# A change to a kernel

A Trainium2 kernel in raw Bass. Each change is traced through the code before it is run; then its result is given, and at the end why.

## The inputs

From the reference program:

~~~python
kernel_name = 'mk_macaron_d1_jaxref_r8_1e8380'
~~~

The reference program's inputs, by name, type and shape:

~~~text
L0_attn_x: float32 [32, 256, 128]
L0_attn_in_w1: float32 [512, 128]
L0_attn_conv_w1: float32 [256, 1, 4]
L0_attn_conv_b1: float32 [256]
L0_attn_xp_w1: float32 [40, 256]
L0_attn_dtp_w1: float32 [256, 8]
L0_attn_dtp_b1: float32 [256]
L0_attn_A_log1: float32 [256, 16]
L0_attn_Dvec1: float32 [256]
L0_attn_out_w1: float32 [128, 256]
L0_attn_in_w2: float32 [512, 128]
L0_attn_conv_w2: float32 [256, 1, 4]
L0_attn_conv_b2: float32 [256]
L0_attn_xp_w2: float32 [40, 256]
L0_attn_dtp_w2: float32 [256, 8]
L0_attn_dtp_b2: float32 [256]
L0_attn_A_log2: float32 [256, 16]
L0_attn_Dvec2: float32 [256]
L0_attn_out_w2: float32 [128, 256]
L0_ffn_gate_w: float32 [8, 128]
L0_ffn_wg: float32 [8, 512, 128]
L0_ffn_wu: float32 [8, 512, 128]
L0_ffn_wd: float32 [8, 128, 512]
~~~

## The kernel

This version passes the check below. Parts that the changes do not touch are left out, as marked.

~~~python
from contextlib import ExitStack
import concourse.bass as bass
from concourse import mybir
F32 = mybir.dt.float32
F32R = mybir.dt.float32r
I32 = mybir.dt.int32
U32 = mybir.dt.uint32
ALU = mybir.AluOpType
ACT = mybir.ActivationFunctionType
AX_X = mybir.AxisListType.X
P = 128
DMA = 16
# ... lines 13 to 36 stand in the diff
    return (u + whole) * len(POOL_UNITS) + sum(m < part for m in POOL_UNITS)
def on_pool(n):
    return n % NSTATE in POOL_UNITS
def on_turn(n):
    return n % NSTATE in TURNED_UNITS
# ... lines 42 to 47 stand in the diff
    return (u + whole) * len(mine) + sum(m < part for m in mine)
def decays_before(u, n):
    return u * NSTATE + n - pool_before(u, n)
def done(steps, name, turn):
    return turn * len(steps) + steps.index(name) + 1
def wait(eng, sem, value):
    if isinstance(value, int) and value <= 0:
        return
    eng.wait_ge(sem, value)
def macaron_kernel(nc, x, gateT, wgT, wuT, wdT, inT, xpT, dtpT, chan, outT, ident, tri, e_rank,
                   e_reset, tile_rank, dest, pad, out):
    T, D = x.shape
    L = 256
    NT = T // P
    NP = T // (2 * L)
    E = gateT.shape[1]
    I = wgT.shape[1] // E
    IC = I // P
    DI = inT.shape[2] // 2
    C = DI // P
    NS = 16
    RK = dtpT.shape[1]
    KW = 4
    BC = 2 * NS
    LOW = 2 * BC
    ROWS = LOW + BC + RK
    S = 2
    W = S * L
    G = 4
# ... lines 77 to 82 left out
    CONV, CB, DTB, DSK, ALOG = 0, 4, 5, 6, 7
    xn_rows = nc.dram_tensor("token_rows", [T, D], F32, kind="Internal").ap()
    rows = nc.dram_tensor("state_rows", [2, 2 * NS, W], F32, kind="Internal").ap()
    yt = nc.dram_tensor("token_outputs", [2 * T + 4 * TP, D], F32, kind="Internal").ap()
    with ExitStack() as ctx:
        def sb(name, shape, dt=F32):
            return ctx.enter_context(nc.sbuf_tensor(name, shape, dt))
        def sem(name):
            return ctx.enter_context(nc.semaphore(name))
        X = sb("X", [P, NT, D])
# ... lines 93 to 98 left out
        dtp_sb = sb("dtp_sb", [ROWS, 2, DI])
        dtp_parts = [sb(f"dtp_{k}", [ROWS, 2, DI], F32R) for k in ("high", "low")]
        out_sb = sb("out_sb", [P, 2, C, D])
        ch = sb("ch", [P, 2, C, ALOG + NS])
        negA = sb("negA", [P, 2, C, NS])
        id_sb = sb("id_sb", [P, P])
# ... lines 105 to 132 left out
        R = 4
        CW = C * W
        BUF = R * (3 * CW + W) + 3 * CW
        buf = sb("buf", [P, BUF])
        PARTS = 2 * TP + 2 * TP + 4 * I + 4 * I
        with nc.sbuf_tensor("parts", [P, PARTS], F32R) as parts:
            pass
        over = sb("over", [P, (R + 1) * CW])
# ... lines 141 to 175 left out
        duT = wd_sb[:, Y_BUFS * G * 2:, :].rearrange("p (q c) d -> p q (c d)", c=C)
# ... lines 177 to 185 left out
        prod = carve(rest, 2 * CW).rearrange("p (b w) -> p b w", b=2)
        Bs = carve(rest + 2 * CW, 2 * W).rearrange("p (b w) -> p b w", b=2)
        tmp = over[:, R * CW:(R + 1) * CW]
        xnT = carve(rest + 3 * CW, 2 * W).rearrange("p (b s t) -> p b s t", b=2, s=S)
# ... lines 190 to 193 left out
        BCs = [sb(f"BCs{r}", [ROWS, W], F32R) for r in (0, 1)]
        bc_out = sb("bc_out", [BC, W])
        BT = I1[:, :, :].rearrange("p r (q n) -> p r q n", n=NS)
        assert G * NS == NT
        scaled = sb("scaled", [P, 2, G, C * P])
        xc = [unit[0], unit[4]]
        zs = [unit[1], unit[5]]
        delta = [unit[2], unit[6]]
        du = [unit[3], unit[7]]
        pairs = [ctx.enter_context(nc.psum_tensor(f"bank{2 * i}_{2 * i + 1}", [P, 1024], F32)) for i in range(4)]
        bank = [pairs[i // 2][:, (i % 2) * 512:(i % 2 + 1) * 512] for i in range(8)]
# ... lines 205 to 208 left out
        def half_in(n, b):
            return 1 if b == (vector_before(0, n) - 1) % 2 else 0
# ... lines 211 to 224 left out
        def _(sp):
            for dst, src in [(id_sb[:, :], ident), (tri_sb[:, :], tri), (gate_sb[:, :], gateT),
                             (rank_sb[:, :], e_rank), (er_sb[:, :], e_reset), (tn_sb[:, :], tile_rank),
                             (dest_sb[:, :, :], dest)]:
                sp.dma_start(dst, src).then_inc(s["loaded_s"], DMA)
# ... lines 230 to 233 left out
            def store_tokens(m, g):
                sp.wait_ge(s["xn_done"], m * NG + g + 1)
                sp.wait_ge(s["xn_act"], m * NG + g + 1)
                sp.dma_start(xn_rows[g * G * P:(g + 1) * G * P, :].rearrange("(t p) d -> p t d", p=P),
# ... lines 238 to 240 left out
            sp.wait_ge(s["dtp_zeroed"], 1)
            for dst, src in [(in_sb[:, :, :], inT.rearrange("r p n -> p r n")),
                             (xp_sb[:, :, :, :], xpT.rearrange("r p c n -> p r c n")),
                             (dtp_sb[BC:BC + RK, :, :], dtpT.rearrange("r k n -> k r n")),
                             (dtp_sb[LOW + BC:, :, :], dtpT.rearrange("r k n -> k r n")),
# ... lines 246 to 251 stand in the diff
            def y_rows(g):
                return yt[bass.ds(g * (2 * G * P), 2 * G * P), :].rearrange("(t p k) d -> p t k d", p=P, k=2)
            outputs_there(0)
            def load_early(g):
                wait(sp, s["comb_done"], g - Y_BUFS + 1)
                sp.dma_start(y_pre[:, g % Y_BUFS, :, :, :], y_rows(g)).then_inc(s[f"y_pre{g % Y_BUFS}"], DMA)
            for g in range(MIDDLE):
                load_early(g)
            def store_rows(u, r):
                sp.wait_ge(s["bc_copied"], u + 1)
                sp.dma_start(rows[r, :, :], bc_out[:, :]).then_inc(s["bc_stored"], DMA)
            def fetch_C(u, r, n):
                if n == 0:
                    sp.wait_ge(s["bc_stored"], (u + 1) * DMA)
                    sp.sem_inc(s["fetch_turn"], 1)
                wait(sp, s["hC_ready"], u * NS + n + 1 - R)
# ... lines 268 to 277 stand in the diff
                    for n in range(NS):
                        if n + FETCH_C < NS:
                            fetch_C(u, r, n + FETCH_C)
                        elif not (last and r == 1):
                            fetch_C(u + 1, 1 - r, n + FETCH_C - NS)
                        if on_pool(n + FETCH_B):
                            if n + FETCH_B < NS:
                                fetch_B(u, r, n + FETCH_B)
# ... lines 286 to 301 left out
            sp.wait_ge(s["gated"], 2 * NP)
            sp.dma_start(wg_sb, wgT).then_inc(s["loaded_w"], DMA)
            sp.dma_start(wu_sb, wuT).then_inc(s["loaded_w"], DMA)
            sp.wait_ge(s["scaled_done"], turned_before(2 * NP, 0))
            sp.wait_ge(s["comb_done"], NG)
            sp.dma_start(wd_sb[:, :, :], wdT).then_inc(s["loaded_w"], DMA)
# ... lines 308 to 310 left out
            for g in range(NG + 3):
                if g < NG:
                    if g >= 4:
                        sp.wait_ge(s["comb_done"], NG + g - 3)
                    sp.dma_start(y_in[:, g % 4, :, :, :], y_rows(g)).then_inc(s[f"y_in{g % 4}"], DMA)
                if g >= 3:
                    h = g - 3
                    sp.wait_ge(s["comb_done"], NG + h + 1)
                    sp.dma_start(out[h * G * P:(h + 1) * G * P, :].rearrange("(t p) d -> p t d", p=P),
                                 X[:, h * G:(h + 1) * G, :]).then_inc(s["stored"], DMA)
            sp.wait_ge(s["stored"], NG * DMA)
        @block.gpsimd
        def _(pool):
            pool.memset(ones_sb[:, :], 1.0).then_inc(s["consts"], 1)
            pool.memset(half[:, :], -0.5).then_inc(s["consts"], 1)
            pool.memset(dtp_sb[:, :, :], 0.0).then_inc(s["dtp_zeroed"], 1)
            pool.dma_start(pad_sb[:, :], pad).then_inc(s["pad_in"], DMA)
            def moe(m):
# ... lines 329 to 333 left out
                for k in range(NBATCH):
                    pool.wait_ge(s["is_col"], m * NBATCH + k + 1)
                    wait(pool, s["hot_pe"], m * NBATCH + k - 1)
                    pool.tensor_tensor(hot_col[:, k % 2, 0:POOL_B, :], is_col[:, k % 2, 0:POOL_B, :],
                                       dest1[:, k * NB:k * NB + POOL_B].unsqueeze(2).broadcast_to([P, POOL_B, COLS]),
                                       ALU.mult).then_inc(s["hot_pool"], 1)
                def get_tokens(i):
                    wait(pool, s["turned_pe"], m * TILES + i - 3)
                    pool.sem_inc(s["out_turn"], 1)
# ... lines 343 to 347 left out
                def put_outputs(i):
                    pool.wait_ge(s["yo_act"], m * TILES + i + 1)
                    pool.sem_inc(s["out_turn"], 1)
# ... lines 351 to 365 left out
            def rstd(p):
                pool.wait_ge(s["dve_norm"], done(DVE_NORM, "aggr", p))
                pool.sem_inc(s["rstd_turn"], 1)
                pool.tensor_scalar(ve[:, G:2 * G], MV[:, :, 0], -1.0, None, ALU.mult)
                pool.tensor_scalar(ve[:, 0:G], MV[:, :, 1], EPS, None, ALU.add).then_inc(s["vareps_pre"], 1)
                pool.wait_ge(s["vareps_pre"], p + 1)
                pool.tensor_tensor(rs[:, 0:G], ve[:, 0:G], half[:, 0:G], ALU.pow).then_inc(s["rstd_pre"], 1)
                pool.wait_ge(s["rstd_pre"], p + 1)
# ... lines 374 to 390 stand in the diff
                N = u * NS + n
                b = n % R
                pool.wait_ge(s["scan_done1"], N + 1)
                pool.wait_ge(s[f"C_in{b}"], (u * (NS // R) + n // R + 1) * DMA)
                wait(pool, s["y_done"], N + 1 - R)
                pool.tensor_tensor(hC[:, b, :].rearrange("p (c w) -> p c w", c=C),
                                   hs[:, b, :].rearrange("p (c w) -> p c w", c=C),
                                   Cs[:, b, :].unsqueeze(1).broadcast_to([P, C, W]),
                                   ALU.mult).then_inc(s["hC_ready"], 1)
# ... lines 400 to 409 left out
            def size_times_input(p, r):
                pool.wait_ge(s["dve_pre"], done(DVE_PRE, f"delta{r}", p))
                pool.tensor_tensor(du[r], delta[r], xc[r], ALU.mult).then_inc(s["du_done"], 1)
# ... lines 413 to 420 left out
        def _(dve):
# ... lines 422 to 434 left out
            def moe(m):
                if m == 1:
                    dve.wait_ge(s["hC_ready"], 2 * NP * NS)
# ... lines 438 to 441 left out
                def stats(g):
# ... lines 443 to 445 left out
                def moments(j):
# ... lines 447 to 460 left out
                    V.tensor_scalar(ve[:, q], ve[:, q], EPS, None, ALU.add).then_inc(s["vareps_done"], 1)
# ... lines 462 to 472 left out
                for j in range(4):
                    if j < 3:
                        moments(j + 1)
                    if m == 1 and j == 0:
                        dve.wait_ge(s["res_done"], 2 * NP)
                    dve.wait_ge(s["rstd_done"], m * 4 + j + 1)
                    q = slice(j * NT // 4, (j + 1) * NT // 4)
                    V.scalar_tensor_tensor(out=shift_all[:, q], in0=mean[:, q], scalar=-1.0, in1=rs[:, q],
                                           op0=ALU.mult, op1=ALU.mult).then_inc(s["shift_all_done"], 1)
# ... lines 482 to 573 left out
                def hidden(i, b, h):
# ... lines 575 to 578 left out
                    V.tensor_tensor(hid[:, b, h * 2 * TP:(h + 1) * 2 * TP], sg[:, h, :], bank[2 + h][:, :],
                                    ALU.mult).then_inc(s["hid_dve"], 1)
# ... lines 581 to 598 left out
            def combine(m, g, rows):
                for k in range(2):
                    for t in range(G):
                        xt = X[:, bass.ds(g * G + t, 1), :].rearrange("p t d -> p (t d)")
                        ins = V.scalar_tensor_tensor(out=xt, in0=rows[:, t, k, :], scalar=wt[:, k, bass.ds(g * G + t, 1)],
                                                     in1=xt, op0=ALU.mult, op1=ALU.add)
                    ins.then_inc(s["comb_done" if k else "comb_first"], 1)
                    if k == 0:
                        dve.wait_ge(s["comb_first"], m * NG + g + 1)
            moe(0)
# ... lines 609 to 615 stand in the diff
                                          id_sb[:, :].unsqueeze(1).broadcast_to([P, KW, P]),
                                          ch[:, r, c, CONV:CONV + KW].unsqueeze(2).broadcast_to([P, KW, P]), ALU.mult)
            ins.then_inc(s["diag_ready"], 1)
# ... lines 619 to 632 left out
            V.tensor_scalar(negA[:, :, :, :], negA[:, :, :, :], -1.0, None, ALU.mult).then_inc(s["negA_done"], 1)
# ... lines 634 to 639 left out
            def layernorm(p):
                wait(dve, s["act_norm"], done(ACT_NORM, "xn", p - 1))
                dve.wait_ge(s["comb_done"], p + 1)
                dve.sem_inc(s["aggr_turn"], 1)
# ... lines 644 to 646 left out
                dve.wait_ge(s["dve_norm"], done(DVE_NORM, "stats", p))
                dve.sem_inc(s["aggr_turn"], 1)
# ... lines 649 to 651 left out
            def split_lo(p, r):
                dve.wait_ge(s["act_pre"], done(ACT_PRE, f"hi{r}", p))
                V.tensor_tensor(BCs[r][LOW:ROWS, :], bank[6][LOW:ROWS, :], BCs[r][LOW:ROWS, :].bitcast(F32),
# ... lines 655 to 661 stand in the diff
                for h in range(S):
                    ins = V.tensor_tensor(gat[:, h * W:(h + 1) * W], bank[4 + h], zs[r][:, h * W:(h + 1) * W], ALU.mult)
                ins.then_inc(s["gated"], 1)
            def product(p, r, n):
# ... lines 666 to 670 left out
                for c in range(C):
                    wait(dve, s[f"scan_done{c}"], N)
                    V.tensor_tensor(bank[c], du[r][:, c * W:(c + 1) * W], B_bank[vector_before(0, n) % 2], ALU.mult).then_inc(s["mul_done"], 1)
            def scan(p, r, n):
# ... lines 675 to 678 left out
                if on_pool(n):
                    turn = pool_before(u, n)
                    dve.wait_ge(s["pool_mul_done"], turn + 1)
                    for c in range(C):
                        dve.wait_ge(s[f"dP_ready{c}"], turn + 1)
# ... lines 684 to 690 stand in the diff
                for c in range(C):
                    w = slice(c * W, (c + 1) * W)
                    if on_turn(n):
                        dve.wait_ge(s[f"turned{c}"], turned_before(u, n) + 1)
# ... lines 695 to 698 left out
                    V.tensor_tensor_scan(hs[:, b, w], dA[:, b, c, :, :].rearrange("p s t -> p (s t)"),
                                         source, 0.0, ALU.mult, ALU.add).then_inc(s[f"scan_done{c}"], 1)
            def pair(p, first, last):
                for r in range(2):
                    u = p * 2 + r
                    pv, rv = (p, 1) if r == 0 else (p + 1, 0)
                    prep = not (last and r == 1)
# ... lines 706 to 739 left out
            dve.wait_ge(s["hC_ready"], 2 * NP * NS)
            dve.wait_ge(s["res_done"], 2 * NP - 1)
# ... lines 742 to 749 left out
        def _(act):
            A = nc.scalar
            def moe(m):
                def evacuate(g):
                    act.wait_ge(s["xt_done"], m * NG + g + 1)
                    wait(act, s["lT_pe"], m * NG + g - 1)
                    A.activation(xnTr[:, g % 2, :], bank[g % 2], ACT.Copy).then_inc(s["xnT_done"], 1)
                def normalise_rows(g):
# ... lines 758 to 760 left out
                    for t in range(ACT_TILES):
                        at = g * G + t
                        ins = A.activation(rowsN[:, g % 4, t, :], X[:, at, :], ACT.Identity,
                                           bias=shift_all[:, at:at + 1], scale=rs[:, at:at + 1])
                    ins.then_inc(s["xn_act"], 1)
                def copy_logitsT(q):
                    act.wait_ge(s["lT_pe"], (m * 4 + q + 1) * G)
                    wait(act, s["lback_pe"], m * 4 + q - 1)
                    A.activation(logitsT[:, q % 2, :], bank[4 + q % 2], ACT.Copy).then_inc(s["lT_act"], 1)
                def copy_logits(q):
                    act.wait_ge(s["lback_pe"], m * 4 + q + 1)
                    A.activation(LG[:, q * 4 * G:(q + 1) * 4 * G, :].rearrange("p (j t) e -> p j t e", j=4),
                                 bank[6].rearrange("p (t j e) -> p j t e", t=G, j=4)[:, :, :, 0:E],
                                 ACT.Copy).then_inc(s["logits_act"], 1)
                if m == 1:
                    act.wait_ge(s["res_done"], 2 * NP)
# ... lines 777 to 792 left out
                A.activation(SLf[:, 1, :], SLf[:, 0, :], ACT.Exp).then_inc(s["route_act"], 1)
# ... lines 794 to 802 left out
                def high_x(i, b):
                    act.wait_ge(s["turned_pe"], m * TILES + i + 1)
                    wait(act, s["up_pe"], 2 * (m * TILES + i) - 2)
                    A.activation(x_hi[:, b, :], bank[6][:, 0:TP], ACT.Copy).then_inc(s["xhi_act"], 1)
# ... lines 807 to 814 left out
                def silu(i, h):
# ... lines 816 to 818 left out
                    A.activation(sg[:, h, :], bank[h][:, :], ACT.Silu).then_inc(s["silu_act"], 1)
                def copy_out(i, q, k):
                    act.wait_ge(s["down_pe"], m * TILES + i + 1)
                    wait(act, s[f"st{q}"], (m * (TILES // 4) + k) * HT * DMA)
                    A.activation(yo[:, q, :, :], bank[7][:, 0:HT * D].rearrange("p (h d) -> p h d", h=HT),
                                 ACT.Copy).then_inc(s["yo_act"], 1)
# ... lines 825 to 839 left out
                four(0)
                with act.Fori(1, TILES // 4 - 1) as k:
                    four(k)
# ... lines 843 to 849 stand in the diff
                ins.then_inc(s["act_pre"], 1)
            def normalise(p):
                act.wait_ge(s["shift_pre"], p + 1)
                wait(act, s["xt_pre"], p)
                for t in range(G):
                    ins = A.activation(xn4[:, t, :], X[:, bass.ds(p * G + t, 1), :].rearrange("p t d -> p (t d)"),
                                       ACT.Identity, bias=shift[:, t:t + 1], scale=rs[:, t:t + 1])
                ins.then_inc(s["act_norm"], 1)
            def copy_gated(u):
                for h in range(2):
                    act.wait_ge(s["gT_pe"], 2 * u + h + 1)
                    A.activation(gat[:, h * W:(h + 1) * W], bank[6 + h], ACT.Copy).then_inc(s["gT_done"], 1)
            def normT(p):
                act.wait_ge(s["xt_pre"], p + 1)
                wait(act, s["pe_pre"], done(PE_PRE, "z1_1", p - 1))
                src = bank[7].rearrange("p (s t) -> p s t", s=S)
                A.activation(xnT[:, 0, :, :], src, ACT.Copy).then_inc(s["act_norm"], 1)
                A.activation(xnT[:, 1, :, ::-1], src, ACT.Copy).then_inc(s["act_norm"], 1)
            def silus(p, r, between):
                for c in range(C):
                    act.wait_ge(s["pe_pre"], done(PE_PRE, f"conv{c}_{r}", p))
                    step(A.activation(xc[r][:, c * W:(c + 1) * W], bank[6 + c], ACT.Silu, bias=ch[:, r, c, CB:CB + 1]))
                between()
                if not isinstance(p, int) or 2 * p + r >= 2:
                    act.wait_ge(s["gated"], 2 * p + r - 1)
                for c in range(C):
                    act.wait_ge(s["pe_pre"], done(PE_PRE, f"z{c}_{r}", p))
                    step(A.activation(zs[r][:, c * W:(c + 1) * W], bank[6 + c], ACT.Silu))
# ... lines 878 to 898 stand in the diff
                             ACT.Copy).then_inc(s["res_done"], 1)
            def decay(p, r, n):
                u = p * 2 + r
                wait(act, s["scan_done1"], u * NS + n + 1 - R)
                if n == 0:
                    act.wait_ge(s["dve_pre"], done(DVE_PRE, f"delta{r}", p))
                for c in range(C):
                    ins = A.activation(dA[:, n % R, c, :, 1:],
                                       delta[r][:, c * W:(c + 1) * W].rearrange("p (s t) -> p s t", s=S)[:, :, 1:],
                                       ACT.Exp, scale=negA[:, r, c, n:n + 1])
                ins.then_inc(s["dA_ready"], 1)
            def decay_to_bank(p, r, n):
                u = p * 2 + r
                for c in range(C):
                    act.wait_ge(s[f"scan_done{c}"], u * NS + n - 1)
                    A.activation(bank[c], delta[r][:, c * W:(c + 1) * W], ACT.Exp,
# ... lines 915 to 921 stand in the diff
                if k == 0:
                    wait(act, s["scaled_done"], turned_before(u, 0))
                A.activation(duT[:, 2 * k:2 * k + 2, :], bank[7].rearrange("p (q d) -> p q d", q=2),
                             ACT.Copy).then_inc(s["duT_done"], 1)
            def scale_by_B(u, n):
                act.wait_ge(s["BT_done"], u + 1)
# ... lines 928 to 934 stand in the diff
                for r in range(2):
# ... lines 936 to 972 stand in the diff
                            normalise(p + 1)
            normalise(0)
            normT(0)
            silus(0, 0, lambda: None)
            split_hi(0, 0)
# ... lines 978 to 983 stand in the diff
            for p in range(1, NP - 1):
                pair(p, False, False)
            pair(NP - 1, False, True)
            copy_gated(2 * NP - 1)
            residual(2 * NP - 1, NP - 1)
            act.wait_ge(s["res_done"], 2 * NP)
            moe(1)
        @block.tensor
        def _(pe):
            M = nc.tensor
            pe.wait_ge(s["loaded_s"], 7 * DMA)
            pe.wait_ge(s["consts"], 2)
            def moe(m):
                def turn(g):
# ... lines 998 to 1032 left out
                M.matmul(bank[6][:, 0:E * NT], tri_sb[:, :], flat, start=True, stop=True).then_inc(s["route_pe"], 1)
                M.matmul(bank[7][:, 0:E * NT], ones_sb[:, :], flat, start=True, stop=True).then_inc(s["route_pe"], 1)
# ... lines 1035 to 1058 left out
                def gate(i, b, h):
# ... lines 1060 to 1077 left out
                def four(k):
                    for q in range(4):
# ... lines 1080 to 1086 left out
                        gate(i, q % 2, 1)
# ... lines 1088 to 1090 left out
                with pe.Fori(1, TILES // 4 - 1) as k:
                    four(k)
                four(TILES // 4 - 1)
# ... lines 1094 to 1105 stand in the diff
            def convolve(p, r, c, half):
                if half == 0:
# ... lines 1108 to 1117 stand in the diff
                                   start=(j == 0), stop=(j == KW - 1), skip_group_check=True)
                if half == 1:
                    ins.then_inc(s["pe_pre"], 1)
            def project_z(p, r):
                for h in range(S):
                    pe.wait_ge(s["act_pre"], done(ACT_PRE, f"xc{h}_{r}", p))
                    for k in range(2):
                        ins = M.matmul(bank[6 + h][:, k * DI:(k + 1) * DI], xnT[:, r, h, k * P:(k + 1) * P],
                                       in_sb[:, r, DI:2 * DI], start=True, stop=True)
                    ins.then_inc(s["pe_pre"], 1)
            def turn_gated(u, r):
# ... lines 1129 to 1137 stand in the diff
                                          gat[:, h * W + k * P:h * W + (k + 1) * P], id_sb[:, :])
# ... lines 1139 to 1145 stand in the diff
                ins.then_inc(s["pe_pre"], 1)
            def project_dt(p, r):
# ... lines 1148 to 1154 stand in the diff
                                       start=(k == 0), stop=(k == 1))
                    ins.then_inc(s["pe_pre"], 1)
# ... lines 1157 to 1163 stand in the diff
                                 out_sb[:, r, c, :], start=(c == 0), stop=False)
                    ins = M.matmul(bank[7][:, t * D:(t + 1) * D], id_sb[:, :], X[:, (u // 2) * G + t, :],
                                   start=False, stop=True)
                ins.then_inc(s["pe_post"], 1)
            def spread(p, r, n):
                turn = vector_before(p * 2 + r, n)
                if n == 0:
                    pe.wait_ge(s["dve_pre"], done(DVE_PRE, f"lo{r}", p))
                wait(pe, s["mul_done"], 2 * (turn - 1))
                b = vector_before(0, n) % 2
                last = max((m for m in TURNED_UNITS if m < n), default=TURNED_UNITS[-1] - NS)
                wait(pe, s[f"scan_done{half_in(last % NS, b)}"], (p * 2 + r) * NS + last + 1)
                M.matmul(B_bank[vector_before(0, n) % 2], sel[:, n:n + 1].broadcast_to([ROWS, P]), BCs[r][:, :],
# ... lines 1177 to 1189 stand in the diff
                    for c in range(C):
                        at = (q % 2) * C * P + c * P
                        ins = M.transpose(bank[7][:, at:at + P], du[r][:, c * W + q * P:c * W + (q + 1) * P], id_sb[:, :])
                ins.then_inc(s["duT_pe"], 1)
            def turn_back(p, r, n):
                u = p * 2 + r
# ... lines 1196 to 1208 stand in the diff
                wait(pe, s["gated"], u)
                pe.wait_ge(s["act_pre"], done(ACT_PRE, f"xc1_{r}", p))
                if u < 2:
                    pe.wait_ge(s["skip_ready"], 1)
                for q in range(G):
                    for c in range(C):
                        at = (q % 2) * DI + c * P
                        M.matmul(bank[4 + q // 2][:, at:at + P], xc[r][:, c * W + q * P:c * W + (q + 1) * P],
# ... lines 1217 to 1228 left out
            def sums(p, r, n, first):
                if n == SUM_LAG:
                    skip(p, r)
                if n >= SUM_LAG:
                    sum_states(p, r, n - SUM_LAG)
                elif not (first and r == 0):
                    sum_states(p if r else p - 1, 1 - r, n - SUM_LAG + NS)
            def pair(p, first, last):
                for r in range(2):
                    u = p * 2 + r
                    pv, rv = (p, 1) if r == 0 else (p + 1, 0)
                    prep = not (last and r == 1)
# ... lines 1241 to 1263 stand in the diff
                            if n == PE_AT["z"]:
                                project_z(pv, rv)
                            if n == PE_AT["xdbl"]:
                                project_x(pv, rv)
                            if n == PE_AT["dt"]:
                                project_dt(pv, rv)
                        if n == PE_AT["gT"] and not (first and r == 0):
                            turn_gated(u - 1, 1 - r)
# ... lines 1272 to 1286 stand in the diff
                         start=True, stop=True).then_inc(s["taps_spread"], 1)
            pe.wait_ge(s["taps_ready"], 1)
            turn_norm(0)
            for k in range(2 * C):
                convolve(0, 0, k // 2, k % 2)
            project_z(0, 0)
            project_x(0, 0)
# ... lines 1294 to 1304 stand in the diff
            pair(NP - 1, False, True)
            for n in range(NS - SUM_LAG, NS):
                sum_states(NP - 1, 1, n)
            turn_gated(2 * NP - 1, 1)
            for half in range(2):
                project_out(2 * NP - 1, 1, half)
            pe.wait_ge(s["res_done"], 2 * NP)
            moe(1)
def kernel(**inputs):
# ... lines 1314 to 1318 left out
    T, D = x.shape[0] * x.shape[1], x.shape[2]
    wg, wu, wd = a["ffn_wg"], a["ffn_wu"], a["ffn_wd"]
    E, I, _ = wg.shape
    NT, IC = T // P, I // P
    NS, RK = a["attn_A_log1"].shape[1], a["attn_dtp_w1"].shape[1]
    DI = a["attn_A_log1"].shape[0]
    C = DI // P
# ... lines 1326 to 1368 left out
~~~

## The check

Each version is built for the chip and then run in the instruction-level simulator with its race detector on. The run must end, and the outputs must be finite and agree with the reference within bounds. A version can fail by a data race, a semaphore race, a deadlock, NaN or inf, wrong values, a read of memory that it has not written, or a refusal by the build. The simulator fills memory that was never written with NaN and refuses most reads of bytes that still belong to an earlier tile. The race detector takes semaphore waits and drains, with what follows from them, as order. Queue order serves between TensorE's matmuls and transposes, except in the row-tile case below; on another engine it does not order a compute instruction's write after an earlier compute instruction's read, whatever the distance. It also counts as data races, when nothing orders them, two engines on one PSUM bank and 32-partition quadrant, reads included; two matmuls from different row tiles of one tiling mode into one bank and quadrant; and two Pool instructions in which different Q7 cores both read or both write the same 16 partitions, the cores being counted from each operand's start partition. A wait on an engine's compute instruction covers its earlier compute instructions. Most reads of SBUF or PSUM bytes last written under another tensor's name are refused, padding included.

## Change 1, to the kernel above

~~~diff
--- before.py
+++ after.py
@@ -13,24 +13,26 @@
 EPS = 1e-5
 DVE_PRE = [f"{s}{r}" for r in (0, 1) for s in ("lo", "delta")]
 ACT_PRE = [f"{s}{r}" for r in (0, 1) for s in (
-    "xc0_", "xc1_", "z0_", "z1_", "hi", "relu0_", "abs0_", "relu1_", "abs1_", "exp", "ln")]
+    "xc0_", "xc1_", "z0_", "z1_", "hi", "abs0_", "abs1_", "exp", "ln")]
 PE_PRE = [f"{s}{r}" for r in (0, 1) for s in (
     "conv0_", "conv1_", "z0_", "z1_", "xdbl", "dt0_", "dt1_")]
 DVE_NORM = ["stats", "aggr"]
 ACT_NORM = ["xn", "xnT", "xnTrev"]
-DVE_AT = {"stats": 0, "gate": 2, "sum": 5, "lo": 8, "size": 12}
-POOL_AT = {"rstd": 0, "du": 12}
-ACT_AT = {"duT0": 0, "duT1": 1, "xn": 2, "silus": 4, "gT": 5, "xnT": 6, "hi": 7, "res": 8, "BT": 9, "parts": 10, "ln": 11}
-PE_AT = {"duT1": 0, "z": 4, "gT": 5, "xt": 6, "xdbl": 6, "out": 7, "dt": 9, "BT": 9, "duT0": 15}
-CONV0_AT, CONV1_AT = {14: 0, 0: 1}, {1: 0, 2: 1}
-SP_AT = {"rows": 9}
+DVE_AT = {"stats": 0, "gate": 3, "sum": 5, "lo": 7, "size": 10}
+POOL_AT = {"rstd": 0, "du": 10}
+ACT_AT = {"xn": 2, "silus": 4, "xnT": 5, "hi": 6, "BT": 7, "parts": 9, "ln": 9, "gT": 12, "res": 13, "duT0": 14,
+          "duT1": 15}
+PE_AT = {"z": 4, "xt": 5, "xdbl": 5, "BT": 7, "dt": 8, "gT": 11, "out": 12, "duT0": 13, "duT1": 14}
+CONV0_AT, CONV1_AT = {12: 0, 13: 1}, {0: 0, 1: 1}
+SP_AT = {"rows": 8}
 EARLY, MIDDLE, Y_BUFS = 9, 12, 3
 NSTATE = 16
-POOL_UNITS = (4, 9, 12, 15)
-TURNED_UNITS = (3, 8, 11, 14)
-SCALE_AT = {1: 3, 6: 11, 9: 14}
-MUL_AT = {1: 4, 6: 9, 9: 12, 11: 15}
-FETCH_C, FETCH_B, DECAY_LEAD, SUM_LAG = 3, 7, 3, 2
+POOL_UNITS = (3, 9, 15)
+TURNED_UNITS = (2, 4, 6, 8, 10, 12, 14)
+SCALE_AT = {1: 4, 3: 6, 7: 10, 9: 12, 11: 14}
+BETWEEN = 8
+MUL_AT = {0: 3, 5: 9, 11: 15}
+FETCH_C, FETCH_B, DECAY_LEAD, SUM_LAG = 3, 7, 3, 3
 ACT_TILES = 2
 def pool_before(u, n):
     whole, part = divmod(n, NSTATE)
@@ -42,6 +44,8 @@
 def turned_before(u, n):
     whole, part = divmod(n, NSTATE)
     return (u + whole) * len(TURNED_UNITS) + sum(m < part for m in TURNED_UNITS)
+def on_vector(n):
+    return not on_pool(n) and not on_turn(n)
 def vector_before(u, n):
     whole, part = divmod(n, NSTATE)
     mine = [m for m in range(NSTATE) if m not in POOL_UNITS and m not in TURNED_UNITS]
@@ -246,6 +250,10 @@
                              (ch[:, :, :, :], chan.rearrange("r p c n -> p r c n")),
                              (out_sb[:, :, :, :], outT.rearrange("r p c n -> p r c n"))]:
                 sp.dma_start(dst, src).then_inc(s["loaded_m"], DMA)
+            for k in range(2 * C):
+                sp.dma_start(dtp_sb[BC + RK:BC + RK + 1, k // C, (k % C) * P:(k % C + 1) * P],
+                             chan[k // C, :, k % C, DTB:DTB + 1].rearrange("p n -> n p"),
+                             allow_slow_non_contiguous=True).then_inc(s["loaded_m"], DMA)
             def outputs_there(m):
                 for b in range(4):
                     sp.wait_ge(s[f"st{b}"], (m + 1) * TILES // 4 * HT * DMA)
@@ -268,10 +276,10 @@
                 sp.dma_start(Cs[:, n % R, :], rows[r, NS + n:NS + n + 1, :].broadcast_to([P, W])
                              ).then_inc(s[f"C_in{n % R}"], DMA)
             def fetch_B(u, r, n):
-                j = POOL_UNITS.index(n)
-                wait(sp, s["pool_mul_done"], pool_before(u, n) - 1)
-                sp.dma_start(Bs[:, j % 2, :], rows[r, n:n + 1, :].broadcast_to([P, W])
-                             ).then_inc(s[f"B_in{j % 2}"], DMA)
+                turn = pool_before(u, n)
+                wait(sp, s["pool_mul_done"], turn - 1)
+                sp.dma_start(Bs[:, turn % 2, :], rows[r, n:n + 1, :].broadcast_to([P, W])
+                             ).then_inc(s[f"B_in{turn % 2}"], DMA)
             def pair_rows(p, last):
                 for r in range(2):
                     u = p * 2 + r
@@ -374,17 +382,17 @@
                 pool.tensor_tensor(shift[:, :], ve[:, G:2 * G], rs[:, 0:G], ALU.mult).then_inc(s["shift_pre"], 1)
             def product(p, r, n):
                 u = p * 2 + r
-                j = POOL_UNITS.index(n)
                 turn = pool_before(u, n)
-                pool.wait_ge(s[f"B_in{j % 2}"], (u * (len(POOL_UNITS) // 2) + j // 2 + 1) * DMA)
+                k, j = turn % 2, POOL_UNITS.index(n)
+                pool.wait_ge(s[f"B_in{k}"], (turn // 2 + 1) * DMA)
                 if j >= 2:
                     pool.wait_ge(s["scan_done1"], u * NS + POOL_UNITS[j - 2] + 1)
                 else:
                     wait(pool, s["scan_done1"], (u - 1) * NS + POOL_UNITS[j - 2] + 1)
                 pool.wait_ge(s["du_done"], u + 1)
-                pool.tensor_tensor(prod[:, j % 2, :].rearrange("p (c w) -> p c w", c=C),
+                pool.tensor_tensor(prod[:, k, :].rearrange("p (c w) -> p c w", c=C),
                                    du[r].rearrange("p (c w) -> p c w", c=C),
-                                   Bs[:, j % 2, :].unsqueeze(1).broadcast_to([P, C, W]),
+                                   Bs[:, k, :].unsqueeze(1).broadcast_to([P, C, W]),
                                    ALU.mult).then_inc(s["pool_mul_done"], 1)
             def times_C(p, r, n):
                 u = p * 2 + r
@@ -609,7 +617,7 @@
             def combine_early(g):
                 dve.wait_ge(s[f"y_pre{g % Y_BUFS}"], (g // Y_BUFS + 1) * DMA)
                 combine(0, g, y_pre[:, g % Y_BUFS, :, :, :])
-            dve.wait_ge(s["loaded_m"], 6 * DMA)
+            dve.wait_ge(s["loaded_m"], 10 * DMA)
             for r in range(2):
                 for c in range(C):
                     ins = V.tensor_tensor(tap_diag[:, r * C + c, :, :],
@@ -655,7 +663,8 @@
                                 ALU.subtract).then_inc(s["dve_pre"], 1)
             def step_size(p, r):
                 dve.wait_ge(s["act_pre"], done(ACT_PRE, f"ln{r}", p))
-                V.tensor_tensor(delta[r], delta[r], pairs[3][:, :], ALU.add).then_inc(s["dve_pre"], 1)
+                V.scalar_tensor_tensor(out=delta[r], in0=pairs[3][:, :], scalar=0.0, in1=tmp, op0=ALU.max,
+                                       op1=ALU.add).then_inc(s["dve_pre"], 1)
             def gate(u, r):
                 dve.wait_ge(s["y_done"], (u + 1) * NS)
                 wait(dve, s["pe_post"], 2 * u)
@@ -684,7 +693,7 @@
                         for q in range(S):
                             w = slice(c * W + q * L, c * W + (q + 1) * L)
                             ins = V.tensor_tensor_scan(hs[:, b, w], bank[c][:, q * L:(q + 1) * L],
-                                                       prod[:, POOL_UNITS.index(n) % 2, w], 0.0, ALU.mult, ALU.add)
+                                                       prod[:, turn % 2, w], 0.0, ALU.mult, ALU.add)
                         ins.then_inc(s[f"scan_done{c}"], 1)
                     return
                 dve.wait_ge(s["dA_ready"], decays_before(u, n) + 1)
@@ -843,7 +852,7 @@
                 four(TILES // 4 - 1)
                 copy_out(TILES - 1, 3, TILES // 4 - 1)
             moe(0)
-            act.wait_ge(s["loaded_m"], 6 * DMA)
+            act.wait_ge(s["loaded_m"], 10 * DMA)
             A.activation(negA[:, :, :, :], ch[:, :, :, ALOG:ALOG + NS], ACT.Exp).then_inc(s["expA_done"], 1)
             act.wait_ge(s["negA_done"], 1)
             def step(ins):
@@ -878,21 +887,20 @@
                 A.preload_act_table_set("natural_log_exp_and_others")
             def split_hi(p, r):
                 act.wait_ge(s["pe_pre"], done(PE_PRE, f"xdbl{r}", p))
-                step(A.activation(BCs[r][:, :], bank[6][0:ROWS, :], ACT.Copy))
+                step(A.activation(BCs[r][:, :], bank[6][0:ROWS, :], ACT.Identity, bias=id_sb[0:ROWS, BC + RK:BC + RK + 1]))
                 wait(act, s["bc_stored"], (p * 2 + r) * DMA)
                 A.activation(bc_out[:, :], bank[6][0:BC, :], ACT.Copy).then_inc(s["bc_copied"], 1)
             def softplus_parts(p, r):
+                if r or p:
+                    act.wait_ge(s["dve_pre"], done(DVE_PRE, f"delta{1 - r}", p - 1 + r))
                 for c, bk in ((0, bank[6]), (1, bank[7])):
                     act.wait_ge(s["pe_pre"], done(PE_PRE, f"dt{c}_{r}", p))
-                    step(A.activation(delta[r][:, c * W:(c + 1) * W], bk[:, :], ACT.Relu,
-                                      bias=ch[:, r, c, DTB:DTB + 1]))
-                    step(A.activation(tmp[:, c * W:(c + 1) * W], bk[:, :], ACT.Abs,
-                                      bias=ch[:, r, c, DTB:DTB + 1]))
+                    step(A.activation(tmp[:, c * W:(c + 1) * W], bk[:, :], ACT.Abs))
             def log1pexp(p, r):
                 act.wait_ge(s["act_pre"], done(ACT_PRE, f"abs1_{r}", p))
                 step(A.activation(tmp, tmp, ACT.Exp, scale=-1.0))
                 act.wait_ge(s["act_pre"], done(ACT_PRE, f"exp{r}", p))
-                step(A.activation(pairs[3][:, :], tmp, ACT.Ln, bias=1.0))
+                step(A.activation(tmp, tmp, ACT.Ln, bias=1.0))
             def residual(u, p):
                 act.wait_ge(s["pe_post"], 2 * u + 2)
                 A.activation(X[:, p * G:(p + 1) * G, :], bank[7].rearrange("p (t d) -> p t d", t=G),
@@ -915,7 +923,7 @@
                                  scale=negA[:, r, c, n:n + 1]).then_inc(s[f"dP_ready{c}"], 1)
             def columns_of_B(u):
                 act.wait_ge(s["BT_pe"], u + 1)
-                A.activation(BT[:, u % 2, :, :], bank[3][:, 0:G * NS].rearrange("p (q n) -> p q n", n=NS),
+                A.activation(BT[:, u % 2, :, :], bank[7][:, 0:G * NS].rearrange("p (q n) -> p q n", n=NS),
                              ACT.Copy).then_inc(s["BT_done"], 1)
             def copy_duT(u, k):
                 act.wait_ge(s["duT_pe"], 2 * u + k + 1)
@@ -928,7 +936,7 @@
                 act.wait_ge(s["duT_done"], 2 * u + 2)
                 wait(act, s["turned1"], turned_before(u, n) - 1)
                 for q in range(G):
-                    ins = A.activation(scaled[:, TURNED_UNITS.index(n) % 2, q, :], duT[:, q, :], ACT.Copy,
+                    ins = A.activation(scaled[:, turned_before(u, n) % 2, q, :], duT[:, q, :], ACT.Copy,
                                        scale=BT[:, u % 2, q, n:n + 1])
                 ins.then_inc(s["scaled_done"], 1)
             def pair(p, first, last):
@@ -936,37 +944,39 @@
                     pv, rv = (p, 1) if r == 0 else (p + 1, 0)
                     prep = not (last and r == 1)
                     for n in range(NS):
-                        if n == ACT_AT["duT0"]:
-                            copy_duT(p * 2 + r, 0)
-                        if n == ACT_AT["duT1"]:
-                            copy_duT(p * 2 + r, 1)
+                        if prep and n == ACT_AT["duT0"]:
+                            copy_duT(2 * pv + rv, 0)
+                        if prep and n == ACT_AT["duT1"]:
+                            copy_duT(2 * pv + rv, 1)
+                        if n == ACT_AT["gT"] and not (first and r == 0):
+                            copy_gated(p * 2 + r - 1)
                         if n + 1 < NS and on_pool(n + 1):
                             decay_to_bank(p, r, n + 1)
                         if not prep and n == ACT_AT["silus"]:
-                            scale_by_B(p * 2 + r, TURNED_UNITS[1])
+                            scale_by_B(p * 2 + r, BETWEEN)
                         if prep and n == ACT_AT["silus"]:
-                            silus(pv, rv, lambda: scale_by_B(p * 2 + r, TURNED_UNITS[1]))
-                        if n == ACT_AT["gT"] and not (first and r == 0):
-                            copy_gated(p * 2 + r - 1)
+                            silus(pv, rv, lambda: scale_by_B(p * 2 + r, BETWEEN))
                         if r == 0 and not last and n == ACT_AT["xnT"]:
                             normT(p + 1)
+                        if prep and n == ACT_AT["parts"]:
+                            softplus_parts(pv, rv)
                         if n + DECAY_LEAD < NS:
                             if not on_pool(n + DECAY_LEAD):
                                 decay(p, r, n + DECAY_LEAD)
-                        elif prep:
+                        elif prep and not on_pool(n + DECAY_LEAD - NS):
                             decay(pv, rv, n + DECAY_LEAD - NS)
                         if n == ACT_AT["res"] and not (first and r == 0):
                             residual(p * 2 + r - 1, p - 1 if r == 0 else p)
                         if n in SCALE_AT:
                             scale_by_B(p * 2 + r, SCALE_AT[n])
-                        if prep and n == ACT_AT["BT"]:
-                            columns_of_B(2 * pv + rv)
+                        if prep and n == ACT_AT["duT1"]:
+                            scale_by_B(2 * pv + rv, TURNED_UNITS[0])
                         if not prep:
                             continue
                         if n == ACT_AT["hi"]:
                             split_hi(pv, rv)
-                        if n == ACT_AT["parts"]:
-                            softplus_parts(pv, rv)
+                        if n == ACT_AT["BT"]:
+                            columns_of_B(2 * pv + rv)
                         if n == ACT_AT["ln"]:
                             log1pexp(pv, rv)
                         if r == 0 and not last and n == ACT_AT["xn"]:
@@ -978,6 +988,9 @@
             columns_of_B(0)
             softplus_parts(0, 0)
             log1pexp(0, 0)
+            for k in range(2):
+                copy_duT(0, k)
+            scale_by_B(0, TURNED_UNITS[0])
             for n in range(DECAY_LEAD):
                 decay(0, 0, n)
             pair(0, True, False)
@@ -1094,12 +1107,11 @@
                 down(TILES - 1, 1, 3)
             moe(0)
             pe.wait_ge(s["yo_act"], TILES)
-            pe.wait_ge(s["loaded_m"], 6 * DMA)
+            pe.wait_ge(s["loaded_m"], 10 * DMA)
             def turn_norm(p):
                 pe.wait_ge(s["act_norm"], done(ACT_NORM, "xn", p))
                 if not (isinstance(p, int) and p == 0):
                     pe.wait_ge(s["act_pre"], done(ACT_PRE, "z1_1", p - 1))
-                    wait(pe, s["gT_done"], 2 * (2 * p - 2))
                 for t in range(G):
                     ins = M.transpose(bank[7][:, t * P:(t + 1) * P], xn4[:, t, :], id_sb[:, :])
                 ins.then_inc(s["xt_pre"], 1)
@@ -1108,10 +1120,12 @@
                     pe.wait_ge(s["act_norm"], done(ACT_NORM, "xnTrev", p))
                     if c == 1:
                         wait(pe, s["duT_done"], 2 * (2 * p + r))
-                    elif r == 1:
-                        pe.wait_ge(s["dve_pre"], done(DVE_PRE, "delta0", p))
-                    elif p:
-                        pe.wait_ge(s["dve_pre"], done(DVE_PRE, "delta1", p - 1))
+                    else:
+                        wait(pe, s["gT_done"], 2 * (2 * p + r - 3) + 1)
+                        if r == 1:
+                            pe.wait_ge(s["dve_pre"], done(DVE_PRE, "delta0", p))
+                        elif p:
+                            pe.wait_ge(s["dve_pre"], done(DVE_PRE, "delta1", p - 1))
                 acc = bank[6 + c].rearrange("p (s t) -> p s t", s=S)
                 for j in (2 * half, 2 * half + 1):
                     ins = M.matmul(acc[:, :, j:], tapW[:, r, KW - 1 - j, c * P:(c + 1) * P], xnT[:, r, :, 0:L - j],
@@ -1129,9 +1143,10 @@
                 pe.wait_ge(s["gated"], u + 1)
                 for h in range(S):
                     if u + 2 < 2 * NP:
-                        pe.wait_ge(s["act_pre"], done(ACT_PRE, f"z{h}_{r}", (u + 2) // 2))
+                        pe.wait_ge(s["dve_pre"], done(DVE_PRE, f"delta{r}", (u + 2) // 2))
                     else:
                         pe.wait_ge(s["duT_done"], 2 * 2 * NP)
+                        pe.wait_ge(s["gT_done"], 2 * u)
                         pe.wait_ge(s["res_done"], u)
                     for k in range(2 * C):
                         ins = M.transpose(bank[6 + h][:, k * P:(k + 1) * P],
@@ -1139,7 +1154,6 @@
                     ins.then_inc(s["gT_pe"], 1)
             def project_x(p, r):
                 pe.wait_ge(s["act_pre"], done(ACT_PRE, f"z0_{r}", p))
-                wait(pe, s["gT_done"], 2 * (2 * p + r - 2) + 1)
                 for c in range(C):
                     ins = M.matmul(bank[6][0:ROWS, :], xp_sb[:, r, c, :], xc[r][:, c * W:(c + 1) * W],
                                    start=(c == 0), stop=(c == C - 1))
@@ -1148,7 +1162,7 @@
                 pe.wait_ge(s["dve_pre"], done(DVE_PRE, f"lo{r}", p))
                 pe.wait_ge(s["bc_copied"], p * 2 + r + 1)
                 pe.wait_ge(s["act_pre"], done(ACT_PRE, f"z1_{r}", p))
-                wait(pe, s["res_done"], 2 * p + r - 1)
+                pe.wait_ge(s["BT_done"], p * 2 + r + 1)
                 for c, bk in ((0, bank[6]), (1, bank[7])):
                     for k in range(2):
                         ins = M.matmul(bk[:, :], dtp_parts[k][:, r, c * P:(c + 1) * P], BCs[r][:, :],
@@ -1157,7 +1171,6 @@
             def project_out(u, r, half):
                 pe.wait_ge(s["gT_done"], 2 * u + 2)
                 wait(pe, s["res_done"], u)
-                pe.wait_ge(s["act_norm"], done(ACT_NORM, "xnTrev", min((u + 1) // 2 + 1, NP - 1)))
                 for t in (2 * half, 2 * half + 1):
                     for c in range(C):
                         M.matmul(bank[7][:, t * D:(t + 1) * D], gat[:, (t * C + c) * P:(t * C + c + 1) * P],
@@ -1177,13 +1190,14 @@
                          start=True, stop=True).then_inc(s["bcB_ready"], 1)
             def turn_B(u):
                 pe.wait_ge(s["bc_copied"], u + 1)
-                if u:
-                    pe.wait_ge(s[f"scan_done{half_in(TURNED_UNITS[1], 1)}"], (u - 1) * NS + TURNED_UNITS[1] + 1)
+                pe.wait_ge(s["act_pre"], done(ACT_PRE, f"z1_{u % 2}", u // 2))
+                pe.wait_ge(s["act_norm"], done(ACT_NORM, "xnTrev", min((u + 1) // 2, NP - 1)))
                 for q in range(G):
-                    ins = M.transpose(bank[3][:, q * NS:(q + 1) * NS], bc_out[0:NS, q * P:(q + 1) * P], id_sb[0:NS, 0:NS])
+                    ins = M.transpose(bank[7][:, q * NS:(q + 1) * NS], bc_out[0:NS, q * P:(q + 1) * P], id_sb[0:NS, 0:NS])
                 ins.then_inc(s["BT_pe"], 1)
             def turn_du(u, r, k):
                 pe.wait_ge(s["du_done"], u + 1)
+                wait(pe, s["res_done"], u - 1)
                 if k:
                     pe.wait_ge(s["duT_done"], 2 * u + 1)
                 for q in (2 * k, 2 * k + 1):
@@ -1196,13 +1210,11 @@
                 pe.wait_ge(s["scaled_done"], turned_before(u, n) + 1)
                 last = max((m for m in TURNED_UNITS if m < n), default=TURNED_UNITS[-1] - NS)
                 wait(pe, s["scan_done1"], u * NS + last + 1)
-                if n == TURNED_UNITS[2] and u + 1 < 2 * NP:
-                    pe.wait_ge(s["BT_done"], u + 2)
                 for c in range(C):
                     wait(pe, s["mul_done"], 2 * (vector_before(u, n) - 1 + c))
                     for q in range(G):
                         ins = M.transpose(turned_bank(n, c)[:, q * P:(q + 1) * P],
-                                          scaled[:, TURNED_UNITS.index(n) % 2, q, c * P:(c + 1) * P], id_sb[:, :])
+                                          scaled[:, turned_before(u, n) % 2, q, c * P:(c + 1) * P], id_sb[:, :])
                     ins.then_inc(s[f"turned{c}"], 1)
             def skip(p, r):
                 u = p * 2 + r
@@ -1241,23 +1253,20 @@
                     for n in range(NS):
                         if on_turn(n + 1):
                             turn_back(p, r, n + 1)
-                        m = n + 2
-                        if m < NS and not on_pool(m) and not on_turn(m) and not on_turn(n):
-                            spread(p, r, m)
-                        elif m >= NS and prep and not on_turn(n):
-                            spread(pv, rv, m - NS)
+                        for m in (n + 1, n + 2):
+                            if on_vector(m) and (on_pool(m - 1) if m == n + 1 else on_vector(m - 1)):
+                                if m < NS:
+                                    spread(p, r, m)
+                                elif prep:
+                                    spread(pv, rv, m - NS)
                         if prep and n == PE_AT["BT"]:
                             turn_B(u + 1)
-                        if prep and n == PE_AT["duT0"]:
-                            turn_du(u + 1, rv, 0)
                         if n != SUM_LAG:
                             sums(p, r, n, first)
-                        if n in CONV0_AT:
-                            v = u + 1 + (n > NS // 2)
-                            if v < 2 * NP:
-                                convolve(v // 2, v % 2, 0, CONV0_AT[n])
-                        if n == PE_AT["duT1"]:
-                            turn_du(u, r, 1)
+                        if on_turn(n) and on_vector(n + 1):
+                            spread(p, r, n + 1)
+                        if n in CONV0_AT and u + 2 < 2 * NP:
+                            convolve((u + 2) // 2, r, 0, CONV0_AT[n])
                         if prep:
                             if n in CONV1_AT:
                                 convolve(pv, rv, 1, CONV1_AT[n])
@@ -1272,15 +1281,14 @@
                         if n == PE_AT["out"] and not (first and r == 0):
                             for half in range(2):
                                 project_out(u - 1, 1 - r, half)
+                        if prep and n == PE_AT["duT0"]:
+                            turn_du(u + 1, rv, 0)
+                        if prep and n == PE_AT["duT1"]:
+                            turn_du(u + 1, rv, 1)
                         if n == PE_AT["xt"] and r == 0 and not last:
                             turn_norm(p + 1)
                         if n == SUM_LAG:
                             sums(p, r, n, first)
-                        if on_turn(n):
-                            if n + 2 < NS:
-                                spread(p, r, n + 2)
-                            elif prep:
-                                spread(pv, rv, n + 2 - NS)
             pe.wait_ge(s["diag_ready"], 1)
             for k in range(2 * C):
                 M.matmul(bank[k], ones_sb[:, :], tap_diag[:, k, :, :].rearrange("p j d -> p (j d)"),
@@ -1294,11 +1302,12 @@
             pe.wait_ge(s["parts_ready"], 1)
             turn_B(0)
             project_dt(0, 0)
-            pe.wait_ge(s["BT_done"], 1)
             for n in range(2):
                 spread(0, 0, n)
-            turn_du(0, 0, 0)
-            convolve(0, 1, 0, 0)
+            for k in range(2):
+                turn_du(0, 0, k)
+            for k in range(2):
+                convolve(0, 1, 0, k)
             pair(0, True, False)
             for p in range(1, NP - 1):
                 pair(p, False, False)
~~~

### Trace

Step 1. The diff, in order.
- Constants: ACT_PRE loses relu; the *_AT tables move. POOL_UNITS goes from (4, 9, 12, 15) to (3, 9, 15), TURNED_UNITS becomes the even units 2 to 14, SUM_LAG goes to 3, and FETCH_C and FETCH_B stay 3 and 7.
- `on_vector` is new.
- SP: four DMAs put dt biases into `dtp_sb` row BC+RK; `loaded_m` targets go to 10.
- `fetch_B`, Pool `product` and the pool scan index `Bs`/`prod` by `turn % 2`.
- `step_size` becomes max(bank, 0) + `tmp`, written to `delta`.
- ACT: `split_hi` gains an identity-column bias; Abs/Ln stay in `tmp`; BT is read from bank 7; `scaled` is indexed by turn; duT copies move to the preceding unit.
- PE: waits in turn_norm, convolve, turn_gated, project_x, project_dt, project_out, turn_B, turn_du and turn_back change; the spread order and prologue change.

Step 2. Bias row. BC = 32 and LOW = 64. `dtp_sb` is zeroed before SP writes (`dtp_zeroed`), and `BC + RK` lies below LOW for RK up to 31, so it was padding. The count is 6 + 2*C = 10 with C = 2, as `DI` and the four `k` values give. `id_sb[0:ROWS, BC+RK]` is 1 on that row only, so `BCs` gets 1 there if the x projection leaves it zero; the `xp_sb` contents are in input code left out. The arithmetic is coherent: the matmul adds the bias and Abs needs none.

Step 3. `tmp` and `delta`. Does Abs overwrite `tmp` under the earlier step_size? `act.wait_ge(s["dve_pre"], done(DVE_PRE, f"delta{1 - r}", p - 1 + r))` names the preceding unit for both r: (p, delta0) for r = 1, (p-1, delta1) for r = 0. Exp to Ln in place has its `exp` wait. `scalar_tensor_tensor` has one PSUM tensor input, which is legal on VectorE. DVE now writes `delta[r]` after `ln`, later than ACT's decays of unit u-2. Closed.

Step 4. Banks 6 and 7, middle unit u preparing u+1. Bank 6: conv0 of u+2 at n = 12 and 13, z at 4, x at 5, dt at 8, gT at 11. Before conv0, `gT_done` must reach 2*(u+2-3)+1 = 2(u-1)+1, the first half of copy_gated(u-1), issued by ACT at 12. turn_gated(u-1) waits for the delta of unit u+1, which covers DVE's read of both banks. Bank 7: conv1 at 0 and 1 waits for `duT_done` 2(u+1), z at 4, xt at 5 waits for z1, turn_B at 7 waits for z1 and `xnTrev`, dt at 8 waits for `BT_done`, gT at 11, out at 12 waits for `gT_done`, duT at 13 and 14 waits for `res_done` >= u. ACT issues that residual at 13, after `project_out`. No cycle there.

Step 5. `duT` and `scaled`. The last scale of unit u is `SCALE_AT` 11 -> 14; copy_duT for u+1 runs at 14 with `scaled_done` >= 7(u+1), so the single `duT` is free. scale_by_B for count k waits for `turned1` >= k-1, which releases buffer k%2. For unit 8 at n = 4 that needs turns of 2 and 4, issued by PE at 1 and 3. Closed.

Step 6. Spreads. Vector units are 0, 1, 5, 7, 11, 13: six, even, so bank parity is the same in every unit. spread(5) goes out at n = 4 after the sums, before turn_back(6) at n = 5, whose second half waits for `mul_done` 2*3. The definition of `turned_bank` is left out; `half_in` and the waits agree with each other.

Step 7. `Bs` and `prod` parity. turn = 3u + j. Product j = 2 waits for the scan of unit 3, j = 0 for unit 9 of u-1, j = 1 for unit 15 of u-1: each is turn-2. `B_in{k}` targets (turn//2 + 1)*16 match alternating fetches. `fetch_B` waits for `pool_mul_done` >= turn-1. On-chip buffers are in order.

Step 8. The DRAM source of `fetch_B`. It reads `rows[r, n:n + 1, :]`, which `store_rows` writes with `bc_stored`. Which wait puts the read after the store? `fetch_B` has only the `pool_mul_done` wait. The `bc_stored` wait on SP is in `fetch_C`, under `if n == 0`. SP calls fetch_C for n + 3 and then fetch_B for n + 7. fetch_C(u+1, ., 0) comes at n = 13. In the earlier version the first Pool unit was 4: 4 + 16 - 7 = 13, so fetch_B followed that wait in the same iteration. Now the first is 3: 3 + 16 - 7 = 12. At n = 12 SP calls fetch_C(u, r, 15), which has no `bc_stored` wait, and then fetches B row 3 of unit u+1.

Step 9. Is there another path? At n = 12 SP has waited for `hC_ready` >= 16u + 12 and `pool_mul_done` >= 3(u+1) - 1, which are products of unit u. Those rest on C and B fetches of unit u, stored earlier. ACT's `wait(act, s["bc_stored"], (p * 2 + r) * DMA)` in split_hi of unit u+1 asks for u+1 stores, that is units 0 to u, not the store of u+1. The store itself is issued around n = 8 (`SP_AT` rows) on the same SP queue, but the Trainium skill's DMA page says two DMAs through one engine or queue are not ordered; only the completion semaphore is. Lines 286 to 301, with the `elif` call for the next unit, are left out; the printed function bodies hold no such wait, and the old schedule did not need one.

Step 10. First occurrence: unit 0, n = 12, fetching rows[1, 3] for unit 1 against store_rows(1, 1). The spacing of about four state steps likely makes the bytes land in time, so values would look right, but nothing orders the pair. The prologue fetch for unit 0 is left out.

Step 11. Weighing. Steps 2 to 7 give no failure on the printed lines. Step 8 gives an unordered DRAM write and read on every schedule, recurring in each following unit. The forecast is a data race on `state_rows`, subject to no wait being hidden in the omitted SP lines.

Verdict before the run: it fails with a data race (chance of passing: 14 in 100).

### Result

The version failed with a data race.

~~~text
RaceCondition: Single-core race (core 0)
READ(state_rows) without proper synchronization with prior op WRITE(state_rows) that updates bc_stored to 32, but this READ only waited on bc_stored >= 16. Both are SDMA packets (numbered per (queue, engine) ring, over the whole run, in the order their producers registered them): prior is packets on HWDGE queue of SP (qSPDynamicHW) engines 0,1,2,3,4,5,6,7,8,9,10,11,12,13,14,15 (#65 on engine 0); current is packets on HWDGE queue of SP (qSPDynamicHW) engines 0,1,2,3,4,5,6,7,8,9,10,11,12,13,14,15 (#70 on engine 0): the two DMAs spray these bytes over their engines differently (or the simulator d [cut]
Prior Instruction I-182 :  SP DMACopy wait:S[bc_copied]>=2 out=[dt.float32@state_rows_set+16384:[[512, 32], [1, 512]]] in=[dt.float32@bc_out_set:[[512, 32], [1, 512]]] queue=qSPDynamicHW mode=Copy oob_is_err=True cce_op=AluOpType.bypass single_packet=False ant_dge_precooked=True  update:S[bc_stored]+=16
Current Instruction I-192 :  SP DMACopy wait:S[pool_mul_done]>=2 out=[dt.float32@buf_set+12800:[[17408, 128], [1, 512]]] in=[dt.float32@state_rows_set+17920:[[0, 128], [1, 512]]] queue=qSPDynamicHW mode=Copy oob_is_err=True cce_op=AluOpType.bypass single_packet=False ant_dge_precooked=True  update:S[B_in1]+=16
~~~

## Why change 1 failed

Another version passed the same check. Against the failing version:

~~~diff
--- before.py
+++ after.py
@@ -277,6 +277,9 @@
                              ).then_inc(s[f"C_in{n % R}"], DMA)
             def fetch_B(u, r, n):
                 turn = pool_before(u, n)
+                if n == POOL_UNITS[0]:
+                    sp.wait_ge(s["bc_stored"], (u + 1) * DMA)
+                    sp.sem_inc(s["fetch_turn"], 1)
                 wait(sp, s["pool_mul_done"], turn - 1)
                 sp.dma_start(Bs[:, turn % 2, :], rows[r, n:n + 1, :].broadcast_to([P, W])
                              ).then_inc(s[f"B_in{turn % 2}"], DMA)
~~~

`fetch_B` reads a DRAM row while nothing makes it wait for the store of that row. `store_rows` issues `sp.dma_start(rows[r, :, :], bc_out[:, :]).then_inc(s["bc_stored"], DMA)`. For unit 1 this is I-182, writing from element 16384 (2 * NS * W = 32 * 512) and raising `bc_stored` to 32. I-192 reads from 17920 = 16384 + 3 * 512, which is `rows[1, 3]`. Its own wait is `pool_mul_done` >= 2, from turn 3, and SP had waited only for `bc_stored` >= 16.

The `bc_stored` wait stands in `fetch_C` under `if n == 0`. With FETCH_C = 3 that call comes at n = 13. With POOL_UNITS[0] = 3 and FETCH_B = 7, the next unit's first B fetch comes at n = 12, one step earlier. In the passing kernel the first Pool unit was 4, so its fetch came at n = 13, after `fetch_C` in the same iteration.

The repair adds `sp.wait_ge(s["bc_stored"], (u + 1) * DMA)` for `n == POOL_UNITS[0]`. It waits for the full completion count, so it cures the race.

The deciding rule is on the Trainium skill's DMA page: a shared queue or engine does not order a DMA's read after an earlier DMA's write; only the completion semaphore does. A chip could therefore read stale or unwritten rows, though the gap from n = 8 to n = 12 makes that unlikely (not run).

The trace in hindsight. Step 8 decided it, with fetch_B at 3 + 16 - 7 = 12 against fetch_C at 13. Step 9 closed the other paths: `hC_ready` >= 16u + 12, `pool_mul_done` >= 3u + 2, and a `bc_stored` wait on ACT that covers only units 0 to u. Step 10 named the exact pair, `rows[1, 3]` against the store for unit 1, which the offsets 17920 and 16384 confirm. Steps 8 and 9 rested on left-out SP lines, including the `elif` that calls for the next unit; the message's `bc_stored >= 16` settles that no wait is hidden there. Steps 2 and 6 leaned on the left-out `xp_sb` contents and `turned_bank`; the passing version, which differs only by the added wait and increment, settles those for the simulator. The trace named no second fault.

To carry over. When a change moves the first unit or the lead of a prefetch, recompute the iteration in which each fetch from a DRAM buffer is issued. Check that it still comes after the wait on the store's completion semaphore, especially if that wait sits inside another fetch routine.
